# A change to a kernel

A Trainium2 kernel in raw Bass. Each change is traced through the code before it is run; then its result is given, and at the end why.

## The inputs

The reference program's inputs, by name, type and shape:

~~~text
x: float32 [6250, 256]
src: int32 [106250]
dst: int32 [106250]
L0_gnn_Wq1: float32 [64, 256]
L0_gnn_bq1: float32 [64]
L0_gnn_Wk1: float32 [64, 256]
L0_gnn_bk1: float32 [64]
L0_gnn_Wv1: float32 [64, 256]
L0_gnn_bv1: float32 [64]
L0_gnn_Ws1: float32 [64, 256]
L0_gnn_bs1: float32 [64]
L0_gnn_Wq2: float32 [64, 64]
L0_gnn_bq2: float32 [64]
L0_gnn_Wk2: float32 [64, 64]
L0_gnn_bk2: float32 [64]
L0_gnn_Wv2: float32 [64, 64]
L0_gnn_bv2: float32 [64]
L0_gnn_Ws2: float32 [64, 64]
L0_gnn_bs2: float32 [64]
L0_gnn_Wo: float32 [256, 64]
L0_gnn_bo: float32 [256]
L0_ffn_Wr: float32 [256, 8]
L0_ffn_br: float32 [8]
L0_ffn_W1: float32 [8, 256, 256]
L0_ffn_b1: float32 [8, 256]
L0_ffn_g1: float32 [8, 256]
L0_ffn_be1: float32 [8, 256]
L0_ffn_m1: float32 [8, 256]
L0_ffn_v1: float32 [8, 256]
L0_ffn_W2: float32 [8, 256, 256]
L0_ffn_b2: float32 [8, 256]
L0_ffn_g2: float32 [8, 256]
L0_ffn_be2: float32 [8, 256]
L0_ffn_m2: float32 [8, 256]
L0_ffn_v2: float32 [8, 256]
L0_ffn_Wo: float32 [8, 256, 256]
L0_ffn_bo: float32 [8, 256]
~~~

## The kernel

This version passes the check below. Parts that the changes do not touch are left out, as marked.

~~~python
from contextlib import ExitStack
import numpy as np
import concourse.bass as bass
from concourse import mybir
F32 = mybir.dt.float32
F32R = mybir.dt.float32r
BF16 = mybir.dt.bfloat16
I32 = mybir.dt.int32
ALU = mybir.AluOpType
ACT = mybir.ActivationFunctionType
AX = mybir.AxisListType
ts = bass.ts
P = 128
N, E, D = 6250, 106250, 256
HEADS, CH = 4, 16
HC = HEADS * CH
EXPERTS, HID = 8, 256
EXPERT_LAYERS = ("W1", "W2", "Wo")
KC = D // P
# ... lines 20 to 25 left out
NG = NT // GROUP
# ... lines 27 to 35 left out
HALF = BLOCKS * STEP
# ... lines 37 to 45 left out
HTOK = GROUP * P // 2
# ... lines 47 to 55 left out
class Steps:
    def __init__(self, eng, done, at=0):
        self.eng, self.done, self.at = eng, done, at
    def __call__(self, instruction):
        self.at = self.at + 1
        instruction.then_inc(self.done, 1)
        self.eng.wait_ge(self.done, self.at)
def build(nc, d):
# ... lines 64 to 66 left out
    sum_t = nc.dram_tensor("running_sums", [EP, ROW], F32, kind="Internal").ap()
# ... lines 68 to 72 left out
    with ExitStack() as whole:
# ... lines 74 to 76 left out
        identity = keep("identity", [P, P])
# ... lines 78 to 144 left out
        with ExitStack() as phase:
            def sb(name, shape, dt=F32):
                return phase.enter_context(nc.sbuf_tensor(name, shape, dt))
            def pb(name):
                return phase.enter_context(nc.psum_tensor(name, [P, 512], F32))
            def sem(name):
                return whole.enter_context(nc.semaphore(name))
# ... lines 152 to 440 left out
        def edge_sem(name):
            return whole.enter_context(nc.semaphore(name))
# ... lines 443 to 451 left out
        def edge_phase(layer):
            with ExitStack() as phase:
                def sb(name, shape, dt=F32):
                    return phase.enter_context(nc.sbuf_tensor(f"{name}_{layer}", shape, dt))
                def pb(name):
                    return phase.enter_context(nc.psum_tensor(f"{name}_{layer}", [P, STEP], F32))
# ... lines 458 to 463 left out
                before = sb("before", [P, STEP])
# ... lines 465 to 666 left out
                self.cut = sb("cut", [P, ROW])
# ... lines 668 to 701 left out
        def node_phase():
            with ExitStack() as phase:
                def sb(name, shape, dt=F32):
                    return phase.enter_context(nc.sbuf_tensor(f"{name}_n", shape, dt))
                def pb(name):
                    return phase.enter_context(nc.psum_tensor(f"{name}_n", [P, 512], F32))
                def sem(name):
                    return whole.enter_context(nc.semaphore(f"{name}_n"))
                G = GROUP
# ... lines 711 to 753 left out
                def _(pe):
                    pe.wait_ge(w_in, 16)
                    pe.wait_ge(ones, 1)
                    def group(g):
                        pe.wait_ge(combined, g + 1)
                        for n, tiles in enumerate(QUADS):
                            for k, u in enumerate(range(tiles.start, tiles.stop)):
                                ins = pe.matmul(psT[n][0:HC, P * k:P * (k + 1)], res.h[:, u, :], identity[:, :],
# ... lines 762 to 764 left out
                        for n in range(4):
                            wait_past(pe, skipped, 4 * g + n - 3)
                            for k, u in enumerate(range(pair(n).start, pair(n).stop)):
                                ins = pe.matmul(psP[n][:, PROJ * k:PROJ * (k + 1)], hT[:, P * u:P * (u + 1)], w_sb[:, :],
# ... lines 769 to 772 left out
                def _(act):
# ... lines 774 to 776 left out
                    def take_h(g):
# ... lines 778 to 794 left out
                def _(dve):
# ... lines 796 to 808 left out
                    def take_projections(g):
                        for n in range(4):
                            dve.wait_ge(product, 4 * g + n + 1)
# ... lines 812 to 818 left out
        def expert_phase():
            with ExitStack() as phase:
                def sb(name, shape, dt=F32):
                    return phase.enter_context(nc.sbuf_tensor(f"{name}_x", shape, dt))
                def pb(name):
                    return phase.enter_context(nc.psum_tensor(f"{name}_x", [P, 512], F32))
                def sem(name):
                    return whole.enter_context(nc.semaphore(f"{name}_x"))
                G = GROUP
                LH, LO = HID // P, EXPERTS * HID // P
                fin, fin_in = results["x"], fin_x_in
                res = NodeResults(sb)
                h_parts = sb("h_parts", [P, G, 2 * HC], F32R)
                hT = sb("hT", [2 * HC, GTOK], F32R)
                hT_one = sb("hT_one", [HC + 2, GTOK], F32R)
                wo_hi = sb("wo_hi", [2 * HC, D], F32R)
                wo_lo = sb("wo_lo", [HC + 2, D], F32R)
# ... lines 836 to 840 left out
                y_hi = sb("y_hi", [P, KC, GTOK], F32R)
                y_lo = sb("y_lo", [P, KC, GTOK], F32R)
                wr = sb("wr", [P, KC, EXPERTS])
                wr_parts = sb("wr_parts", [P, KC, 2, EXPERTS], F32R)
                br = sb("br", [P, EXPERTS])
                gate = sb("gate", [P, G, EXPERTS])
                red = sb("red", [P, G])
                gate_parts = sb("gate_parts", [P, G, 3, EXPERTS], F32R)
                gT = sb("gT", [3 * EXPERTS, GTOK], F32R)
                bo24 = sb("bo24", [3 * EXPERTS, D], F32R)
                bn = sb("bn", [P, 2, 5, LO])
# ... lines 852 to 857 stand in the diff
                total = sb("total", [P, G, D])
                wo_raw, wo_one_raw, bo_raw = full[:, 0, 0:D], full[0:HC + 2, 1, 0:D], full[0:3 * EXPERTS, 2, 0:D]
                low_rows = full[:, 3, 0:D].bitcast(F32R)
# ... lines 861 to 868 stand in the diff
                    "residual", "stats_done", "aggregated", "rooted", "norm", "y_ready", "y_high"))
                smax, gap_ready, exp_ready, gate_ready, bias_added = (sem(n) for n in (
                    "smax", "gap_ready", "exp_ready", "gate_ready", "bias_added"))
                ones, stacked, stack_in = sem("ones"), sem("stacked"), sem("stack_in")
                in_bank, bank_read = sem("in_bank"), [sem(f"bank_read{i}") for i in range(2)]
# ... lines 874 to 880 stand in the diff
                def bank_of(use):
                    return psA[use % 2]
                def reads_before(p, use):
                    return (9 if use % 2 == 0 else 8) * p + use // 2
                def wait_free(pe, p, use):
# ... lines 886 to 888 left out
                def wait_read(eng, p, use):
                    eng.wait_ge(bank_read[use % 2], reads_before(p, use) + 1)
                def wait_in_bank(eng, p, use):
                    eng.wait_ge(in_bank, USES * p + use + 1)
                def pairs(use_of_kind):
                    return slice(2 * use_of_kind, min(2 * use_of_kind + 2, G))
                QUADS = (slice(0, 4), slice(4, G))
                order = [(0, 0)] + [z for e in range(EXPERTS) for z in ((e, 1), (e + 1, 0))][:-1]
                place = {z: 4 * n for n, z in enumerate(order)}
# ... lines 898 to 928 stand in the diff
                                     total[:, :, :]).then_inc(stored, 16)
                    sp.wait_ge(stored, 16 * (NG + 1))
                @block.gpsimd
                def _(pool):
                    features = d["x"].rearrange("(i p) c -> p i c", p=P)
                    for p in range(NG):
# ... lines 935 to 937 left out
                            gather_results(pool, fin, p, fin_in)
                        if p >= 1:
                            pool.wait_ge(added, FREE_ADDED + OUTS * (p - 1) + G)
                        pool.dma_start(x[:, :, :], features[:, G * p:G * (p + 1), :]).then_inc(x_in, 16)
                    pool.wait_ge(x_in, 16 * NG)
# ... lines 943 to 962 stand in the diff
                                        out, of = bank_of(PROJECT + n)[:, D * k:D * (k + 1)], slice(P * u, P * (u + 1))
                                        pe.matmul(out, hT[:, of], wo_hi[:, :], start=True, stop=False)
                                        ins = pe.matmul(out, hT_one[:, of], wo_lo[:, :], start=False, stop=True)
                                    ins.then_inc(in_bank, 1)
                            return go
                        def turn_y(uses):
                            def go():
                                pe.wait_ge(y_ready, p + 1)
                                for n in uses:
                                    wait_free(pe, p, TURN_Y + n)
                                    for k, u in enumerate(range(pairs(n).start, pairs(n).stop)):
                                        for c in range(KC):
                                            at = 2 * P * c + P * k
                                            ins = pe.transpose(bank_of(TURN_Y + n)[:, at:at + P], y[:, u, P * c:P * (c + 1)], identity[:, :])
# ... lines 977 to 1017 stand in the diff
                                both, high = (bank_of(ROUTE)[:, at:at + n * EXPERTS] for n in (2, 1))
                                pe.matmul(both, y_hi[:, 0, of], wr_parts[:, 0, :, :], start=True, stop=False)
                                for c in range(KC):
                                    pe.matmul(high, y_lo[:, c, of], wr_parts[:, c, 0, :], start=False, stop=False)
                                ins = pe.matmul(both, y_hi[:, 1, of], wr_parts[:, 1, :, :], start=False, stop=True)
                            ins.then_inc(in_bank, 1)
                        def turn_gate():
                            pe.wait_ge(gate_ready, g + 1)
                            for n, tiles in enumerate(QUADS):
                                wait_free(pe, g, TURN_GATE + n)
                                for k, u in enumerate(range(tiles.start, tiles.stop)):
                                    ins = pe.transpose(bank_of(TURN_GATE + n)[0:3 * EXPERTS, P * k:P * (k + 1)],
                                                       gate_parts[:, u, :, :].rearrange("p k e -> p (k e)").bitcast(F32), identity[:, :])
                                ins.then_inc(in_bank, 1)
# ... lines 1032 to 1070 stand in the diff
                            exponentials_of(act, res).then_inc(weights_ready, 1)
                        def take_h():
                            for n, tiles in enumerate(QUADS):
                                wait_in_bank(act, p, TURN_H + n)
                                of, turned = slice(P * tiles.start, P * tiles.stop), bank_of(TURN_H + n)[:, 0:P * (tiles.stop - tiles.start)]
                                act.activation(hT[:, of], turned, ACT.Copy)
                                act.activation(hT_one[0:HC, of], turned[0:HC, :], ACT.Copy).then_inc(bank_read[(TURN_H + n) % 2], 1)
                        def squash(uses):
                            def go():
                                for n in uses:
                                    wait_in_bank(act, p, PROJECT + n)
                                    tiles = pairs(n)
                                    act.activation(y[:, tiles, :], bank_of(PROJECT + n)[:, 0:D * (tiles.stop - tiles.start)]
                                                   .rearrange("p (u c) -> p u c", c=D), ACT.Sigmoid).then_inc(bank_read[(PROJECT + n) % 2], 1)
                            return go
                        def root():
                            act.wait_ge(aggregated, p + 1)
                            act.activation(rstd[:, :], mv[:, :, 1], ACT.Sqrt, bias=eps[:, 0:1]).then_inc(rooted, 1)
                        def high_y(uses):
                            def go():
                                for n in uses:
                                    wait_in_bank(act, p, TURN_Y + n)
                                    width = P * (pairs(n).stop - pairs(n).start)
                                    at = P * pairs(n).start
                                    act.activation(y_hi[:, :, at:at + width],
# ... lines 1096 to 1116 stand in the diff
                                           gate[:, :, :].rearrange("p i e -> p (i e)"), ACT.Exp).then_inc(exp_ready, 1)
                        def take_gate():
                            for n, tiles in enumerate(QUADS):
                                wait_in_bank(act, g, TURN_GATE + n)
# ... lines 1121 to 1170 stand in the diff
                            dve.wait_ge(weights_ready, p + 1)
                            res.sum_parts(dve, Steps(dve, comb, COMB * p + res.DISTANCES), of, fin)
                        def finish():
                            step = Steps(dve, comb, COMB * p + res.DISTANCES + res.SUMS)
                            step(res.finish(dve, step, skip[:, of, :]))
                            high, low = h_parts[:, :, 0:HC], h_parts[:, :, HC:2 * HC]
                            step(dve.tensor_copy(high, res.h[:, :, :]))
                            dve.tensor_tensor(low, res.h[:, :, :], high.bitcast(F32), ALU.subtract).then_inc(combined, 1)
                        def add_x(uses):
                            def go():
                                if uses[0] == 0:
                                    dve.wait_ge(x_in, 16 * p + 16)
                                tiles = slice(pairs(uses[0]).start, pairs(uses[-1]).stop)
                                for n in uses:
                                    wait_read(dve, p, PROJECT + n)
                                dve.tensor_tensor(x[:, tiles, :], x[:, tiles, :], y[:, tiles, :], ALU.add).then_inc(residual, 1)
                            return go
                        def statistics():
                            dve.wait_ge(residual, 2 * p + 2)
                            for u in range(G):
                                ins = dve.bn_stats(stat[:, u, :], x[:, u, :])
                            ins.then_inc(stats_done, 1)
                        def moments():
                            dve.wait_ge(stats_done, p + 1)
                            layer_norm_moments(Steps(dve, norm, NORM * p), mv[:, :, 0], mv[:, :, 1], stat)
                            dve.sem_inc(aggregated, 1)
                        def normalise():
                            dve.wait_ge(rooted, p + 1)
                            Steps(dve, norm, NORM * p + 7)(dve.reciprocal(rstd[:, :], rstd[:, :]))
                            for u in range(G):
                                ins = dve.tensor_scalar(y[:, u, :], x[:, u, :], mv[:, u, 0:1], rstd[:, u:u + 1], ALU.subtract, ALU.mult)
                            ins.then_inc(y_ready, 1)
                        def low_y(uses):
                            def go():
                                for n in uses:
                                    dve.wait_ge(y_high, 4 * p + n + 1)
                                    width = P * (pairs(n).stop - pairs(n).start)
                                    at = P * pairs(n).start
                                    dve.tensor_tensor(y_lo[:, :, at:at + width],
# ... lines 1210 to 1228 stand in the diff
                            wait_in_bank(dve, g, ROUTE)
                            scores = bank_of(ROUTE)[:, 0:G * 2 * EXPERTS].rearrange("p (u n e) -> p u n e", n=2, e=EXPERTS)
                            step(dve.tensor_tensor(gate[:, :, :], scores[:, :, 1, :], br[:, :].unsqueeze(1).to_broadcast(every), ALU.add))
                            step(dve.tensor_tensor(gate[:, :, :], gate[:, :, :], scores[:, :, 0, :], ALU.add))
                            dve.sem_inc(bank_read[ROUTE % 2], 1)
                            step(dve.tensor_reduce(red[:, :], gate[:, :, :], AX.X, ALU.max))
                            step(dve.tensor_tensor(gate[:, :, :], gate[:, :, :], red[:, :].unsqueeze(2).to_broadcast(every), ALU.subtract))
                            dve.sem_inc(gap_ready, 1)
                        def weigh():
# ... lines 1238 to 1243 left out
                            dve.tensor_tensor(gate_parts[:, :, 1, :], gate[:, :, :], gate_parts[:, :, 0, :].bitcast(F32), ALU.subtract).then_inc(gate_ready, 1)
                        def add_biases(e, uses):
                            dve.wait_ge(added, FREE_ADDED + OUTS * g + G * e)
                            for n in uses:
                                tiles = pairs(n)
                                wait_in_bank(dve, g, BIAS + n)
                                dve.tensor_tensor(total[:, tiles, :], total[:, tiles, :],
                                                  bank_of(BIAS + n)[:, 0:(tiles.stop - tiles.start) * D].rearrange("p (u c) -> p u c", c=D),
                                                  ALU.add).then_inc(bias_added, 1)
                            dve.wait_ge(bias_added, 4 * g + uses[-1] + 1)
# ... lines 1254 to 1282 stand in the diff
                                add_biases(1, (0, 1))
                            run(pieces, e, 0)
# ... lines 1285 to 1292 stand in the diff
        first.close()
        results["x"] = whole.enter_context(nc.sbuf_tensor("fin_x", [P, GROUP, ROW], F32))
        pieces = [P, len(EXPERT_LAYERS) * EXPERTS, KC * HID]
        w_hi = whole.enter_context(nc.sbuf_tensor("expert_w_hi", pieces, F32R))
        w_lo = whole.enter_context(nc.sbuf_tensor("expert_w_lo", pieces, F32R))
# ... lines 1298 to 1342 left out
~~~

## The check

Each version is built for the chip and then run in the instruction-level simulator with its race detector on. The run must end, and the outputs must be finite and agree with the reference within bounds. A version can fail by a data race, a semaphore race, a deadlock, NaN or inf, wrong values, a read of memory that it has not written, or a refusal by the build. The simulator fills memory that was never written with NaN and refuses most reads of bytes that still belong to an earlier tile.

## Change 1, to the kernel above

~~~diff
--- before.py
+++ after.py
@@ -852,6 +852,7 @@
                 scale = sb("scale", [P, 2, LO])
                 offset = sb("offset", [P, 2, LO])
                 bn_eps = sb("bn_eps", [P, 1])
+                warm = sb("warm", [P, 1])
                 full = sb("full", [P, 4, HTOK])
                 hid_hi = [sb(f"hid_hi{n}", [P, LH, GTOK], F32R) for n in range(2)]
                 hid_lo = [sb(f"hid_lo{n}", [P, LH, GTOK], F32R) for n in range(2)]
@@ -861,8 +862,9 @@
                 psH = [pb(f"psH{i}") for i in range(3)]
                 psO = [pb(f"psO{i}") for i in range(3)]
                 psA = [pb(f"psA{i}") for i in range(2)]
-                consts_in, bn_in, bn_eps_set, bn_rooted, bn_step, folded, wr_split = (sem(n) for n in (
-                    "consts_in", "bn_in", "bn_eps_set", "bn_rooted", "bn_step", "folded", "wr_split"))
+                wo_in, gate_consts_in, bn_in, bn_eps_set, bn_rooted, bn_step, folded, wr_split = (sem(n) for n in (
+                    "wo_in", "gate_consts_in", "bn_in", "bn_eps_set", "bn_rooted", "bn_step", "folded", "wr_split"))
+                cut_in, wo_stacked, wo_stack_in = sem("cut_in"), sem("wo_stacked"), sem("wo_stack_in")
                 x_in, combined, weights_wanted, weights_ready, comb = (sem(n) for n in (
                     "x_in", "combined", "weights_wanted", "weights_ready", "comb"))
                 residual, stats_done, aggregated, rooted, norm, y_ready, y_high = (sem(n) for n in (
@@ -874,7 +876,8 @@
                 formed, relued, parted, out_formed, added, stored = (sem(n) for n in (
                     "hid_formed", "hid_relued", "hid_parted", "out_formed", "out_added", "out_stored"))
                 block = phase.enter_context(nc.Block(no_gpsimd_drain=True))
-                CONSTS, STACKED = 10, 7
+                WO_LOADS, GATE_LOADS = 4, 5
+                WO_STACKED, STACKED = 4, 2
                 TURN_H, PROJECT, TURN_Y = 0, 2, 6
                 ROUTE, TURN_GATE, BIAS = 10, 11, 13
                 USES = 17
@@ -898,31 +901,38 @@
                 PER = 4 * len(order)
                 OUTS = EXPERTS * G
                 FREE_RELUED, FREE_PARTED, FREE_OUT, FREE_ADDED = 2 * len(psH), 4, G, len(psO)
-                def all_groups(eng, before, experts):
+                def hid_bank(n):
+                    return psH[n % len(psH)]
+                def out_bank(n):
+                    return psO[n % len(psO)]
+                def all_groups(before, hidden, experts, after=None):
                     for slot in sorted(before(0)):
                         before(0)[slot]()
-                    with eng.Fori(0, NG - 1) as g:
-                        experts(g, before(g + 1))
-                    experts(NG - 1, {})
+                        if after and slot in after:
+                            after[slot]()
+                    hidden(0, 0, 0)
+                    for g in range(NG):
+                        experts(g, before(g + 1) if g + 1 < NG else {})
+                def next_hidden(hidden, g, e):
+                    if e + 1 < EXPERTS:
+                        hidden(g, e + 1, 0)
+                    elif g + 1 < NG:
+                        hidden(g + 1, 0, 0)
                 def run(pieces, e, n):
                     if (e, n) in pieces:
                         pieces[e, n]()
                 @block.sync
                 def _(sp):
                     sp.sem_inc(stored, 16)
-                    sp.dma_start(bn[:, :, :, :], d["bn"]).then_inc(bn_in, 16)
+                    sp.dma_start(res.cut[:, :], sum_t[2 * (HALF - 1)].partition_broadcast(P)).then_inc(cut_in, 16)
                     for to, name in ((wo_raw[0:HC, :], d["wo_bo"][0:HC, :]), (wo_raw[HC:2 * HC, :], d["wo_bo"][0:HC, :]),
-                                     (wo_one_raw[0:HC + 1, :], d["wo_bo"]), (wo_one_raw[HC + 1:HC + 2, :], d["wo_bo"][HC:HC + 1, :]),
-                                     (wr[:, :, :], d["wr"].rearrange("(k p) e -> p k e", p=P)),
-                                     (br[:, :], d["br"].partition_broadcast(P)),
-                                     (bo_raw[0:EXPERTS, :], d["bo8"]), (bo_raw[EXPERTS:2 * EXPERTS, :], d["bo8"]),
-                                     (bo_raw[2 * EXPERTS:3 * EXPERTS, :], d["bo8"]),
-                                     (res.cut[:, :], sum_t[2 * (HALF - 1)].partition_broadcast(P))):
-                        sp.dma_start(to, name).then_inc(consts_in, 16)
+                                     (wo_one_raw[0:HC + 1, :], d["wo_bo"]), (wo_one_raw[HC + 1:HC + 2, :], d["wo_bo"][HC:HC + 1, :])):
+                        sp.dma_start(to, name).then_inc(wo_in, 16)
+                    sp.wait_ge(wo_stacked, WO_STACKED)
+                    sp.dma_start(wo_lo[HC + 1:HC + 2, :].bitcast(F32), low_rows[HC + 1:HC + 2, :].bitcast(F32)).then_inc(wo_stack_in, 16)
                     sp.wait_ge(stacked, STACKED)
-                    for to, of in ((wo_lo[HC + 1:HC + 2, :], low_rows[HC + 1:HC + 2, :]),
-                                   (bo24[2 * EXPERTS:3 * EXPERTS, :], low_rows[2 * EXPERTS:3 * EXPERTS, :])):
-                        sp.dma_start(to.bitcast(F32), of.bitcast(F32)).then_inc(stack_in, 16)
+                    sp.dma_start(bo24[2 * EXPERTS:3 * EXPERTS, :].bitcast(F32),
+                                 low_rows[2 * EXPERTS:3 * EXPERTS, :].bitcast(F32)).then_inc(stack_in, 16)
                     with sp.Fori(0, NG) as g:
                         sp.wait_ge(added, FREE_ADDED + OUTS * (g + 1))
                         sp.dma_start(d["out"].rearrange("(i p) c -> p i c", p=P)[:, ts(g, G), :],
@@ -943,20 +953,20 @@
                 @block.tensor
                 def _(pe):
                     pe.sem_inc(out_formed, FREE_OUT)
-                    pe.wait_ge(consts_in, 16 * CONSTS)
                     def before(p):
                         def turn_h():
                             pe.wait_ge(combined, p + 1)
                             for n, tiles in enumerate(QUADS):
                                 wait_free(pe, p, TURN_H + n)
                                 for k, u in enumerate(range(tiles.start, tiles.stop)):
-                                    ins = pe.matmul(bank_of(TURN_H + n)[:, P * k:P * (k + 1)], h_parts[:, u, :].bitcast(F32), identity[:, :],
-                                                    start=True, stop=True)
+                                    ins = pe.transpose(bank_of(TURN_H + n)[:, P * k:P * (k + 1)], h_parts[:, u, :].bitcast(F32), identity[:, :])
                                 ins.then_inc(in_bank, 1)
                         def project(uses):
                             def go():
                                 wait_read(pe, p, TURN_H)
                                 wait_read(pe, p, TURN_H + 1)
+                                pe.wait_ge(ones, 1)
+                                pe.wait_ge(wo_stack_in, 16)
                                 for n in uses:
                                     wait_free(pe, p, PROJECT + n)
                                     for k, u in enumerate(range(pairs(n).start, pairs(n).stop)):
@@ -977,41 +987,45 @@
                                     ins.then_inc(in_bank, 1)
                             return go
                         return {(2, 0): turn_h, (2, 1): project((0, 1)), (3, 0): project((2, 3)),
-                                (6, 1): turn_y((0, 1)), (7, 0): turn_y((2, 3))}
+                                (6, 1): turn_y((0, 1)), (6, 2): turn_y((2, 3))}
                     def product(out, first, last, *operands):
                         (a_hi, a_lo), (b_hi, b_lo) = operands
                         pe.matmul(out, a_hi, b_hi, start=first, stop=False)
                         pe.matmul(out, a_hi, b_lo, start=False, stop=False)
                         return pe.matmul(out, a_lo, b_hi, start=False, stop=last)
+                    def hidden(g, e, layer):
+                        if e == 0 and layer == 0:
+                            wait_read(pe, g, TURN_Y + 2)
+                            wait_read(pe, g, TURN_Y + 3)
+                        n0 = PER * g + place[e, layer]
+                        for m in range(LH):
+                            for half in range(2):
+                                n, of = n0 + 2 * m + half, slice(HTOK * half, HTOK * (half + 1))
+                                pe.wait_ge(relued, 2 * (n + 1))
+                                if layer == 1:
+                                    pe.wait_ge(parted, FREE_PARTED + PER * g + place[e, 0] + 3 + half)
+                                for c in range(KC):
+                                    hi, lo = (y_hi, y_lo) if layer == 0 else (hid_hi[0], hid_lo[0])
+                                    w_at = slice(HID * c + P * m, HID * c + P * (m + 1))
+                                    ins = product(hid_bank(n)[:, 0:HTOK], c == 0, c == KC - 1,
+                                                  (w_hi[:, EXPERTS * layer + e, w_at], w_lo[:, EXPERTS * layer + e, w_at]),
+                                                  (hi[:, c, of], lo[:, c, of]))
+                                ins.then_inc(formed, 1)
                     def experts(g, pieces):
-                        def hidden(e, layer):
-                            n0 = place[e, layer]
-                            for m in range(LH):
-                                for half in range(2):
-                                    n, of = n0 + 2 * m + half, slice(HTOK * half, HTOK * (half + 1))
-                                    pe.wait_ge(relued, FREE_RELUED + 2 * (PER * g + max(0, n + 1 - len(psH))))
-                                    if layer == 1:
-                                        pe.wait_ge(parted, FREE_PARTED + PER * g + place[e, 0] + 3 + half)
-                                    for c in range(KC):
-                                        hi, lo = (y_hi, y_lo) if layer == 0 else (hid_hi[0], hid_lo[0])
-                                        w_at = slice(HID * c + P * m, HID * c + P * (m + 1))
-                                        ins = product(psH[n % len(psH)][:, 0:HTOK], c == 0, c == KC - 1,
-                                                      (w_hi[:, EXPERTS * layer + e, w_at], w_lo[:, EXPERTS * layer + e, w_at]),
-                                                      (hi[:, c, of], lo[:, c, of]))
-                                    ins.then_inc(formed, 1)
                         def outputs(e):
                             pe.wait_ge(parted, FREE_PARTED + PER * g + place[e, 1] + 4)
                             for u in range(G):
-                                n, of = G * e + u, slice(P * u, P * (u + 1))
-                                pe.wait_ge(added, FREE_ADDED + OUTS * g + max(0, n + 1 - len(psO)))
+                                n, of = OUTS * g + G * e + u, slice(P * u, P * (u + 1))
+                                pe.wait_ge(added, n + 1)
                                 for c in range(KC):
                                     w_at = slice(HID * c, HID * (c + 1))
-                                    ins = product(psO[n % len(psO)][:, 0:D], c == 0, c == KC - 1,
+                                    ins = product(out_bank(n)[:, 0:D], c == 0, c == KC - 1,
                                                   (hid_hi[1][:, c, of], hid_lo[1][:, c, of]),
                                                   (w_hi[:, EXPERTS * 2 + e, w_at], w_lo[:, EXPERTS * 2 + e, w_at]))
                                 ins.then_inc(out_formed, 1)
                         def route():
                             wait_free(pe, g, ROUTE)
+                            pe.wait_ge(wr_split, 2)
                             for u in range(G):
                                 of = slice(P * u, P * (u + 1))
                                 at = 2 * EXPERTS * u
@@ -1032,39 +1046,42 @@
                         def biases(uses):
                             wait_read(pe, g, TURN_GATE)
                             wait_read(pe, g, TURN_GATE + 1)
+                            pe.wait_ge(stack_in, 16)
                             for n in uses:
                                 wait_free(pe, g, BIAS + n)
                                 for k, u in enumerate(range(pairs(n).start, pairs(n).stop)):
                                     ins = pe.matmul(bank_of(BIAS + n)[:, D * k:D * (k + 1)], gT[:, P * u:P * (u + 1)], bo24[:, :],
                                                     start=True, stop=True)
                                 ins.then_inc(in_bank, 1)
-                        wait_read(pe, g, TURN_Y + 2)
-                        wait_read(pe, g, TURN_Y + 3)
-                        hidden(0, 0)
                         route()
                         for e in range(EXPERTS):
-                            hidden(e, 1)
+                            hidden(g, e, 1)
                             if e == 1:
                                 biases((0, 1))
                             run(pieces, e, 0)
-                            if e + 1 < EXPERTS:
-                                hidden(e + 1, 0)
+                            next_hidden(hidden, g, e)
                             if e == 0:
                                 turn_gate()
                             if e == 1:
                                 biases((2, 3))
                             run(pieces, e, 1)
                             outputs(e)
-                    pe.wait_ge(ones, 1)
-                    pe.wait_ge(wr_split, 2)
-                    pe.wait_ge(stack_in, 32)
-                    all_groups(pe, before, experts)
+                            run(pieces, e, 2)
+                    all_groups(before, hidden, experts)
                 @block.scalar
                 def _(act):
                     act.sem_inc(relued, FREE_RELUED)
-                    act.wait_ge(bn_eps_set, 1)
-                    act.wait_ge(bn_in, 16)
-                    act.activation(scale[:, :, :], bn[:, :, 4, :], ACT.Sqrt, bias=bn_eps[:, 0:1]).then_inc(bn_rooted, 1)
+                    act.dma_start(bn[:, :, :, :], d["bn"]).then_inc(bn_in, 16)
+                    for to, name in ((wr[:, :, :], d["wr"].rearrange("(k p) e -> p k e", p=P)),
+                                     (br[:, :], d["br"].partition_broadcast(P)),
+                                     (bo_raw[0:EXPERTS, :], d["bo8"]), (bo_raw[EXPERTS:2 * EXPERTS, :], d["bo8"]),
+                                     (bo_raw[2 * EXPERTS:3 * EXPERTS, :], d["bo8"])):
+                        act.dma_start(to, name).then_inc(gate_consts_in, 16)
+                    def root_bn():
+                        act.wait_ge(bn_eps_set, 1)
+                        act.wait_ge(bn_in, 16)
+                        act.activation(scale[:, :, :], bn[:, :, 4, :], ACT.Sqrt, bias=bn_eps[:, 0:1]).then_inc(bn_rooted, 1)
+                        act.activation(warm[:, :], bn_eps[:, :], ACT.Sigmoid)
                     def before(p):
                         def merge_weights():
                             act.wait_ge(weights_wanted, p + 1)
@@ -1096,21 +1113,23 @@
                                                    bank_of(TURN_Y + n)[:, :].rearrange("p (c n) -> p c n", c=KC)[:, :, 0:width],
                                                    ACT.Copy).then_inc(y_high, 1)
                             return go
-                        return {(0, 1): merge_weights, (2, 0): take_h, (2, 1): squash((0, 1)), (3, 1): squash((2, 3)), (5, 1): root,
-                                (6, 1): high_y((0, 1)), (7, 0): high_y((2, 3))}
+                        return {(0, 1): merge_weights, (2, 0): take_h, (2, 1): squash((0, 1)), (3, 0): squash((2, 3)), (5, 0): root,
+                                (6, 1): high_y((0, 1)), (6, 2): high_y((2, 3))}
+                    def hidden(g, e, layer):
+                        if g == 0 and e == 0 and layer == 0:
+                            act.wait_ge(folded, 1)
+                        for m in range(LH):
+                            for half in range(2):
+                                n, of = PER * g + place[e, layer] + 2 * m + half, slice(HTOK * half, HTOK * (half + 1))
+                                act.wait_ge(formed, n + 1)
+                                act.wait_ge(parted, n + 1)
+                                if layer == 1 and m == 0 and half == 0:
+                                    act.wait_ge(out_formed, OUTS * g + G * e + G)
+                                at = LH * e + m
+                                for to in (full[:, n % 4, :], hid_hi[layer][:, m, of]):
+                                    act.activation(to, hid_bank(n)[:, 0:HTOK], ACT.Relu, bias=offset[:, layer, at:at + 1],
+                                                   scale=scale[:, layer, at:at + 1]).then_inc(relued, 1)
                     def experts(g, pieces):
-                        def hidden(e, layer):
-                            for m in range(LH):
-                                for half in range(2):
-                                    n, of = place[e, layer] + 2 * m + half, slice(HTOK * half, HTOK * (half + 1))
-                                    act.wait_ge(formed, PER * g + n + 1)
-                                    act.wait_ge(parted, PER * g + n + 1)
-                                    if layer == 1 and m == 0 and half == 0:
-                                        act.wait_ge(out_formed, OUTS * g + G * e + G)
-                                    at = LH * e + m
-                                    for to in (full[:, n % 4, :], hid_hi[layer][:, m, of]):
-                                        act.activation(to, psH[n % len(psH)][:, 0:HTOK], ACT.Relu, bias=offset[:, layer, at:at + 1],
-                                                       scale=scale[:, layer, at:at + 1]).then_inc(relued, 1)
                         def exponentials():
                             act.wait_ge(gap_ready, g + 1)
                             act.activation(gate[:, :, :].rearrange("p i e -> p (i e)"),
@@ -1121,50 +1140,51 @@
                                 act.activation(gT[:, P * tiles.start:P * tiles.stop],
                                                bank_of(TURN_GATE + n)[0:3 * EXPERTS, 0:P * (tiles.stop - tiles.start)],
                                                ACT.Copy).then_inc(bank_read[(TURN_GATE + n) % 2], 1)
-                        hidden(0, 0)
                         exponentials()
                         for e in range(EXPERTS):
-                            hidden(e, 1)
+                            hidden(g, e, 1)
                             run(pieces, e, 0)
-                            if e + 1 < EXPERTS:
-                                hidden(e + 1, 0)
+                            next_hidden(hidden, g, e)
                             if e == 0:
                                 take_gate()
                             run(pieces, e, 1)
-                    act.wait_ge(folded, 1)
-                    all_groups(act, before, experts)
+                            run(pieces, e, 2)
+                    all_groups(before, hidden, experts, {(0, 1): root_bn})
                 @block.vector
                 def _(dve):
                     dve.sem_inc(parted, FREE_PARTED)
                     dve.sem_inc(added, FREE_ADDED)
                     dve.memset(hT_one[HC:HC + 2, :].bitcast(F32), 1.0).then_inc(ones, 1)
                     dve.memset(bn_eps[:, :], BN_EPS).then_inc(bn_eps_set, 1)
-                    step = Steps(dve, bn_step)
-                    dve.wait_ge(bn_rooted, 1)
-                    step(dve.reciprocal(scale[:, :, :], scale[:, :, :]))
-                    step(dve.tensor_tensor(scale[:, :, :], scale[:, :, :], bn[:, :, 1, :], ALU.mult))
-                    step(dve.tensor_tensor(offset[:, :, :], bn[:, :, 0, :], bn[:, :, 3, :], ALU.subtract))
-                    step(dve.tensor_tensor(offset[:, :, :], offset[:, :, :], scale[:, :, :], ALU.mult))
-                    step(dve.tensor_tensor(offset[:, :, :], offset[:, :, :], bn[:, :, 2, :], ALU.add))
-                    dve.sem_inc(folded, 1)
-                    dve.wait_ge(consts_in, 16 * CONSTS)
-                    dve.tensor_copy(wr_parts[:, :, 0, :], wr[:, :, :]).then_inc(wr_split, 1)
-                    dve.wait_ge(wr_split, 1)
-                    dve.tensor_tensor(wr_parts[:, :, 1, :], wr[:, :, :], wr_parts[:, :, 0, :].bitcast(F32), ALU.subtract).then_inc(wr_split, 1)
-                    stack = Steps(dve, stacked)
-                    tail = slice(HC, HC + 2)
-                    stack(dve.tensor_copy(wo_hi[:, :], wo_raw))
-                    stack(dve.tensor_copy(wo_lo[tail, :], wo_one_raw[tail, :]))
-                    stack(dve.tensor_copy(bo24[:, :], bo_raw))
-                    stack(dve.tensor_tensor(wo_lo[0:HC, :], wo_one_raw[0:HC, :], wo_hi[0:HC, :].bitcast(F32), ALU.subtract))
-                    stack(dve.tensor_tensor(low_rows[tail, :], wo_one_raw[tail, :], wo_lo[tail, :].bitcast(F32), ALU.subtract))
-                    stack(dve.tensor_tensor(low_rows[0:3 * EXPERTS, :], bo_raw, bo24[:, :].bitcast(F32), ALU.subtract))
-                    dve.sem_inc(stacked, 1)
+                    def constants():
+                        tail = slice(HC, HC + 2)
+                        stack_wo = Steps(dve, wo_stacked)
+                        dve.wait_ge(wo_in, 16 * WO_LOADS)
+                        stack_wo(dve.tensor_copy(wo_lo[tail, :], wo_one_raw[tail, :]))
+                        stack_wo(dve.tensor_copy(wo_hi[:, :], wo_raw))
+                        stack_wo(dve.tensor_tensor(wo_lo[0:HC, :], wo_one_raw[0:HC, :], wo_hi[0:HC, :].bitcast(F32), ALU.subtract))
+                        stack_wo(dve.tensor_tensor(low_rows[tail, :], wo_one_raw[tail, :], wo_lo[tail, :].bitcast(F32), ALU.subtract))
+                        step = Steps(dve, bn_step)
+                        dve.wait_ge(bn_rooted, 1)
+                        step(dve.reciprocal(scale[:, :, :], scale[:, :, :]))
+                        step(dve.tensor_tensor(scale[:, :, :], scale[:, :, :], bn[:, :, 1, :], ALU.mult))
+                        step(dve.tensor_tensor(offset[:, :, :], bn[:, :, 0, :], bn[:, :, 3, :], ALU.subtract))
+                        step(dve.tensor_tensor(offset[:, :, :], offset[:, :, :], scale[:, :, :], ALU.mult))
+                        step(dve.tensor_tensor(offset[:, :, :], offset[:, :, :], bn[:, :, 2, :], ALU.add))
+                        dve.sem_inc(folded, 1)
+                        dve.wait_ge(gate_consts_in, 16 * GATE_LOADS)
+                        dve.tensor_copy(wr_parts[:, :, 0, :], wr[:, :, :]).then_inc(wr_split, 1)
+                        dve.wait_ge(wr_split, 1)
+                        dve.tensor_tensor(wr_parts[:, :, 1, :], wr[:, :, :], wr_parts[:, :, 0, :].bitcast(F32), ALU.subtract).then_inc(wr_split, 1)
+                        stack = Steps(dve, stacked)
+                        stack(dve.tensor_copy(bo24[:, :], bo_raw))
+                        stack(dve.tensor_tensor(low_rows[0:3 * EXPERTS, :], bo_raw, bo24[:, :].bitcast(F32), ALU.subtract))
                     every = [P, G, EXPERTS]
                     COMB, NORM, SMAX = res.DISTANCES + res.SUMS + res.FINISH + 2, 8, 8
                     def before(p):
                         of = ts(p, G)
                         def sum_parts():
+                            dve.wait_ge(cut_in, 16)
                             dve.wait_ge(fin_in, 16 * G * (p + 1))
                             res.distances(dve, Steps(dve, comb, COMB * p), of, fin)
                             dve.sem_inc(weights_wanted, 1)
@@ -1210,19 +1230,19 @@
                                                       bank_of(TURN_Y + n)[:, :].rearrange("p (c n) -> p c n", c=KC)[:, :, 0:width],
                                                       y_hi[:, :, at:at + width].bitcast(F32), ALU.subtract).then_inc(bank_read[(TURN_Y + n) % 2], 1)
                             return go
-                        return {(0, 1): sum_parts, (1, 0): finish,
-                                (3, 0): add_x((0, 1)), (4, 0): add_x((2, 3)), (4, 1): statistics, (5, 0): moments,
-                                (6, 0): normalise, (6, 1): low_y((0, 1)), (7, 0): low_y((2, 3))}
+                        return {(0, 2): sum_parts, (1, 0): finish,
+                                (3, 0): add_x((0, 1)), (3, 2): add_x((2, 3)), (4, 0): statistics, (4, 2): moments,
+                                (5, 2): normalise, (6, 1): low_y((0, 1)), (6, 2): low_y((2, 3))}
+                    def low_part(g, e, layer, k):
+                        m, half = divmod(k, 2)
+                        n, of = PER * g + place[e, layer] + k, slice(HTOK * half, HTOK * (half + 1))
+                        dve.wait_ge(relued, FREE_RELUED + 2 * (n + 1))
+                        dve.tensor_tensor(hid_lo[layer][:, m, of], full[:, n % 4, :], hid_hi[layer][:, m, of].bitcast(F32),
+                                          ALU.subtract).then_inc(parted, 1)
+                    def low_parts(g, e, layer):
+                        for k in range(2 * LH):
+                            low_part(g, e, layer, k)
                     def experts(g, pieces):
-                        def low_part(e, layer, k):
-                            m, half = divmod(k, 2)
-                            n, of = place[e, layer] + k, slice(HTOK * half, HTOK * (half + 1))
-                            dve.wait_ge(relued, FREE_RELUED + 2 * (PER * g + n + 1))
-                            dve.tensor_tensor(hid_lo[layer][:, m, of], full[:, n % 4, :], hid_hi[layer][:, m, of].bitcast(F32),
-                                              ALU.subtract).then_inc(parted, 1)
-                        def low_parts(e, layer):
-                            for k in range(2 * LH):
-                                low_part(e, layer, k)
                         def score():
                             step = Steps(dve, smax, SMAX * g)
                             dve.wait_ge(added, FREE_ADDED + OUTS * g)
@@ -1254,29 +1274,30 @@
                             for n in uses:
                                 dve.sem_inc(bank_read[(BIAS + n) % 2], 1)
                         def add_output(e, u):
-                            n = G * e + u
+                            n = OUTS * g + G * e + u
                             so_far = x if e == 0 else total
-                            dve.wait_ge(out_formed, FREE_OUT + OUTS * g + n + 1)
+                            dve.wait_ge(out_formed, FREE_OUT + n + 1)
                             if e >= 1:
-                                dve.wait_ge(added, FREE_ADDED + OUTS * g + n - G + 1)
-                            dve.scalar_tensor_tensor(total[:, u, :], psO[n % len(psO)][:, 0:D], gate[:, u, e:e + 1], so_far[:, u, :],
+                                dve.wait_ge(added, FREE_ADDED + n - G + 1)
+                            dve.scalar_tensor_tensor(total[:, u, :], out_bank(n)[:, 0:D], gate[:, u, e:e + 1], so_far[:, u, :],
                                                      ALU.mult, ALU.add).then_inc(added, 1)
                         def add_outputs(e):
                             if e == 0:
                                 dve.wait_ge(stored, 16 * g + 16)
                                 dve.wait_ge(gate_ready, g + 1)
-                            following = e + 1 < EXPERTS
-                            if following:
-                                low_part(e + 1, 0, 0)
-                                low_part(e + 1, 0, 1)
+                            following = (g, e + 1) if e + 1 < EXPERTS else (g + 1, 0)
+                            if following[0] < NG:
+                                low_part(*following, 0, 0)
+                                low_part(*following, 0, 1)
                             for u in range(G):
                                 add_output(e, u)
-                                if following and u < 2:
-                                    low_part(e + 1, 0, 2 + u)
-                        low_parts(0, 0)
+                                if following[0] < NG and u < 2:
+                                    low_part(*following, 0, 2 + u)
+                                if u == 3:
+                                    run(pieces, e, 1)
                         score()
                         for e in range(EXPERTS):
-                            low_parts(e, 1)
+                            low_parts(g, e, 1)
                             if e == 0:
                                 weigh()
                             if e == 1:
@@ -1285,8 +1306,8 @@
                             add_outputs(e)
                             if e == 1:
                                 add_biases(2, (2, 3))
-                            run(pieces, e, 1)
-                    all_groups(dve, before, experts)
+                            run(pieces, e, 2)
+                    all_groups(before, low_parts, experts, {(1, 0): constants})
         results["n"] = first.enter_context(nc.sbuf_tensor("fin_n", [P, NT, ROW], F32))
         edge_phase(0)
         node_phase()
~~~

### Trace

1. The diff, hunk by hunk.
 - `warm` [P,1] is added in SBUF.
 - `consts_in` is split into `wo_in` and `gate_consts_in`. `cut_in`, `wo_stacked` and `wo_stack_in` are new.
 - The counts become WO_LOADS 4, GATE_LOADS 5, WO_STACKED 4 and STACKED 2.
 - `all_groups` becomes a Python loop, with the next group's `hidden(g+1,0,0)` pulled into e=7. `hid_bank` and `out_bank` use global n.
 - SP loads cut and wo, then issues two stacking DMAs under separate semaphores.
 - PE: `turn_h` becomes a transpose, and the start-up waits move into `project`, `route` and `biases`.
 - ACT issues the bn, wr, br and bo loads. `root_bn` follows slot (0,1).
 - DVE: `constants` follows slot (1,0). The pieces move to new slots, and slot 1 runs inside `add_outputs` at u==3.

2. Hidden counters. `order` is (0,0),(0,1),(1,0)…(7,1), so PER = 64. PE waits `relued` ≥ 2*(n+1), and ACT starts it at 6. At n=0 the wait is for 2, at n=3 for 8 (one pair done, so bank 0 is free), and at n=64 for 130 (62 pairs, n=0..61). Bank 64%3=1 was last used by n=61, so it is free. ACT and PE both use `hid_bank(n)`. For `full[:, n % 4]`, `parted` ≥ n+1 with 4 preset means n-4 is done. This closes.

3. Outputs. N=6250 gives 49 tiles, and the four `pairs` fit G=7, so OUTS=56. PE waits `added` ≥ n+1 with 3 preset: n-2 adds are done, so n-3 has been read. At n=56 the bank is 56%3=2, and n=53 is done. DVE uses the same `out_bank(n)` and waits `out_formed` ≥ 7+n+1. This closes.

4. Can the pulled-in `hidden(g+1,0,0)` meet old y_hi, or deadlock? It waits the reads of TURN_Y+2 and +3. `turn_y` sits at (6,1) and (6,2) on PE, `high_y` at the same slots on ACT, and `low_y((0,1))` in DVE's `add_outputs(6)` after u=3. PE has issued `turn_y((0,1))` before `outputs(6)`, so `low_y` never waits for an output still behind it. `turn_y((2,3))` waits for `low_y((0,1))`, and DVE reaches that. y_hi is overwritten only after PE's transpose, which follows `hidden(g,7,0)`; the Trainium skill's TensorE page states that matmuls complete in program order. At e=7 DVE's `low_part(g+1,0,0)` needs ACT's hidden, which needs (6,2), already behind. No cycle appears.

5. Slots (3,0) to (5,2). PE projects at (2,1) and (3,0), ACT squashes at (2,1) and (3,0), and DVE adds at (3,0) and (3,2). `statistics` at (4,0) waits `residual` 2p+2, after both adds. `moments` at (4,2) precedes ACT's `root` at (5,0), and `normalise` at (5,2) waits `rooted`. The order is sound, and for p=0 the sorted slots give the same order.

6. Start-up operands.
 - `turn_h` writes fp32 from a bitcast fp32 source into a [P,P] region of a 512-column fp32 bank, and `identity` is fp32. That is the transpose form `turn_y` uses.
 - `warm` is written by ACT after `bn_eps_set`, and nothing reads it.
 - cut is waited by `cut_in` in `sum_parts`.
 - wr and bo are waited by `gate_consts_in` 80, all five DMAs. br falls under the same wait, earlier on DVE than `score`.
 - wo is waited by `wo_in` 64. `wr_split` 2 is waited in `route`, and `ones` in `project`. Each new name has its writer.

7. `wo_raw`, `wo_one_raw`, `bo_raw` and `low_rows` are views of `full[:,0..3]`, the buffer that ACT's hidden writes. What keeps ACT off them? `folded` is incremented before `gate_consts_in` is even awaited, so `act.wait_ge(folded, 1)` does not cover `bo_raw` or the second use of `low_rows`. However, ACT's first hidden also waits `formed` ≥ 1, from PE's `hidden(0,0,0)`, which waits for DVE's `low_y((2,3))` read. That comes after `constants` in DVE program order, and `Steps` waits each stacking instruction. DVE's own reads and writes of `full` are therefore finished. That half closes.

8. The SP DMAs also read `low_rows`. The first, row HC+1 into `wo_lo`, increments `wo_stack_in`. `project` waits 16 on it, and `project` precedes `hidden(0,0,0)` on PE. ACT's `full` write follows `formed`, so this read is ordered.

9. The second DMA reads `low_rows[2 * EXPERTS:3 * EXPERTS, :]`, which is `full[16:24, 3, 0:256]`, after `stacked` 2, and increments `stack_in`. The only printed wait on `stack_in` is `pe.wait_ge(stack_in, 16)` inside `biases`, first called at e=1 of group 0. ACT's `hidden(0,0,0)` at m=1, half=1 has n=3, and it writes `full[:, 3, :]`, all 128 partitions and HTOK=448 columns. This overlaps the DMA's source in partitions 16..23, columns 0..255.

10. Does any chain reach that ACT write from the DMA's completion? ACT waits `formed` ≥ 4, `parted` ≥ 4 (met by the preset 4) and `folded`. PE before `formed` 4 has passed `combined`, `ones`, `wo_stack_in`, bank waits and `y_ready`, never `stack_in`. DVE passes `stacked` itself but never waits for SP's DMA. SP's later waits concern `added` and `stored` and do not gate that ACT write. `wo_stack_in` belongs to the earlier DMA, issued before this one, and cannot prove the later one's completion; the DMA page says only the full increment shows that all data has landed. The old code waited `stack_in` 32 on PE ahead of `all_groups`, which ordered both reads before any `formed`. That wait has moved past hidden (0,0) and (0,1).

11. The destination side: what the DMA puts into bo24 rows 16..23 is first read in `biases`, after the wait, so that is ordered. Only the source is exposed. The left-out `wait_free` lines and the left-out part of `weigh` have no evident place for a `stack_in` wait before hidden; `weigh` runs after n=3 in any case.

12. Weighing. Counts, banks and slot order close, and no deadlock is seen. The one fault is the unordered pair: SP's DMA read of `full[16:24,3,0:256]` against ACT's Relu write of `full[:,3,:]` at n=3. In time the DMA would normally finish long before, so values would likely be right, but no semaphore orders the two, and a race detector that follows waits should report it. Forecast: a data race.

Verdict before the run: it fails with a data race (chance of passing: 17 in 100).

### Result

The version failed with a data race.

~~~text
RaceCondition: Single-core race (core 0)
WRITE(full_x) without proper synchronization with prior op READ(full_x) that updates stack_in_x to 16, but this WRITE only waited on stack_in_x >= 0. The prior op is SDMA packets on HWDGE queue of SP (qSPDynamicHW) engines 0,1,2,3,4,5,6,7 (#713 on engine 0).
Prior Instruction I-10083 :  SP DMACopy wait:S[stacked_x]>=2 out=[dt.float32@bo24_x_set+4096:[[256, 8], [1, 256]]] in=[dt.float32@full_x_set+30016:[[1792, 8], [1, 256]]] queue=qSPDynamicHW mode=Copy oob_is_err=True cce_op=AluOpType.bypass single_packet=False ant_dge_precooked=False  update:S[stack_in_x]+=16
Current Instruction I-17274 : ACT Activation wait:S[hid_parted_x]>=4 out=[dt.float32@full_x_set+1344:[[1792, 128], [1, 448]]] in=[dt.float32@psH0_x_set:[[512, 128], [1, 448]], dt.float32@offset_x_set+1:[[32, 128], [1, 1]], dt.float32@scale_x_set+1:[[32, 128], [1, 1]], 0] func=ActivationFunctionType.Relu  update:S[hid_relued_x]++1
~~~

## Trying a fix

Steps 9 and 10 found it. I-10083 is SP's DMA from low_rows[16:24] (offset 30016 = 16*1792+1344) raising stack_in to 16; I-17274 is the Relu write of full[:, 3, :] at n=3 (offset 1344), whose own wait is parted 4. The wait moved into biases was its only guard.

~~~diff
--- before.py
+++ after.py
@@ -1119,4 +1119,5 @@
                         if g == 0 and e == 0 and layer == 0:
                             act.wait_ge(folded, 1)
+                            act.wait_ge(stack_in, 16)
                         for m in range(LH):
                             for half in range(2):
~~~

ACT now waits for the sole stack_in increment before its first Relu into full, so all of these writes follow the DMA read. The DMA needs stacked 2, which DVE reaches in constants before its first low_parts, and constants needs nothing from ACT's hidden; no cycle appears. No memory or count changes. The main risk is a second fault in the moved slots, hidden until now because the run stopped in group 0. Chance of passing: 88 in 100.

The patched version passed the check.

The pass confirms that the missing wait was the fault and that no second fault stops this check; the patched version was not run on a chip. The patch cures the fault. It waits before n=0, though slot 3 is first written at n=3, so the overlap of ACT's first three hidden steps with the DMA is given up in group 0. The wait could stand just before n=3, or on PE before that step's `formed`.

## Why change 1 failed

The deciding rule comes from the code and the message: the DMA's source is scratch that ACT reuses, so its completion must be ordered before that reuse, besides before `biases` reads `bo24`. The Trainium skill's DMA page adds that only the full increment shows that a DMA has finished. Before the change, `pe.wait_ge(stack_in, 32)` stood ahead of `all_groups`, so every `formed` implied that both reads were over.

A chip has no order here either: a late DMA would put Relu values into `bo24`. The early issue makes that unlikely; not run.

The trace in hindsight. Steps 9 and 10 decided it, and both hold. Step 10's "moved past hidden (0,0) and (0,1)" is true but short: (1,0) and (1,1) also come before the first `biases`. Step 8 is consistent with the report, which names `stack_in_x` only. Step 11's remark on `wait_free` and `weigh` rested partly on left-out lines; the message confirms that no such wait reached ACT. The pass of the patched version settles that steps 2 to 5 hide no other failure that this check sees.

To carry over. When a start-up wait moves from before a loop to the first consumer of a DMA's destination, check the DMA's source as well: if its bytes are written again later, as in a view of scratch memory, find what overwrites them first and whether the waits before that write still imply the DMA's completion.
